# A change to a kernel

A Trainium2 kernel in raw Bass. Each change is traced through the code before it is run; then its result is given, and at the end why.

## The inputs

From the reference program:

~~~python
kernel_name = 'mk_gnn_resnorm_d4_gnn_r8_05caa0'
~~~

The reference program's inputs, by name, type and shape:

~~~text
x: float32 [6250, 96]
src: int32 [200000]
dst: int32 [200000]
edge_attr_96: float32 [200000, 96]
L0_gnn_W: float32 [96, 96]
L0_gnn_att_src: float32 [4, 24]
L0_gnn_att_dst: float32 [4, 24]
L0_gnn_bias: float32 [96]
L0_gnn_gamma: float32 [96]
L0_gnn_beta: float32 [96]
L1_gnn_weight: float32 [96, 96]
L1_gnn_bias: float32 [96]
L2_gnn_Wq: float32 [96, 96]
L2_gnn_bq: float32 [96]
L2_gnn_Wk: float32 [96, 96]
L2_gnn_bk: float32 [96]
L2_gnn_We: float32 [96, 96]
L2_gnn_be: float32 [96]
L2_gnn_Wv: float32 [96, 96]
L2_gnn_bv: float32 [96]
L3_gnn_W1: float32 [96, 96]
L3_gnn_b1: float32 [96]
L3_gnn_W2: float32 [96, 96]
L3_gnn_b2: float32 [96]
~~~

## The kernel

This version passes the check below. Parts that the changes do not touch are left out, as marked.

~~~python
from contextlib import ExitStack
import concourse.bass as bass
from concourse import mybir
P = 128
NODES = 6250
EDGES = 200000
D = 96
NB = -(-NODES // P)
TAIL = NODES - (NB - 1) * P
GROUP = 4
GROUPS = 4
BODY = GROUP * GROUPS
EDGE_TILES = -(-EDGES // P)
STEPS = -(-(EDGE_TILES + NB - 1) // BODY) * BODY
ITERS = STEPS // BODY
TILES = STEPS
REACHED = STEPS - NB + 1
NSC = -(-STEPS // P)
PITCH = 104
H0, C0 = 4, 24
H2, C2 = 8, 12
PARTS0 = 3 * 2 * H0
T0 = D + H0
NO_NODE = 60000
PB = 7
PROJ_ITERS = NB // PB
TILE_ROWS = TILES // 16
E0, E1 = 1, GROUP - 1
BIG = 1000.0
F32 = mybir.dt.float32
BF16 = mybir.dt.bfloat16
I32 = mybir.dt.int32
ALU = mybir.AluOpType
ACT = mybir.ActivationFunctionType
AX = mybir.AxisListType.X
RMAX = bass.bass_isa.ReduceOp.max
VECTORS = ["L0_gnn_att_src", "L0_gnn_att_dst", "L0_gnn_bias", "L0_gnn_gamma", "L0_gnn_beta",
           "L3_gnn_b1", "L3_gnn_b2"]
HALVES = ((0, NB // 2 + 1), (NB // 2 + 1, NB))
assert TILES % 16 == 0 and PROJ_ITERS * PB == NB and TILES * P >= EDGES
def gnn_stack(nc, ins, out):
    with ExitStack() as ctx:
        def sb(name, shape, dt=F32):
            return ctx.enter_context(nc.sbuf_tensor(name, shape, dt))
        def sem(name):
            return ctx.enter_context(nc.semaphore(name))
        def sems(name, n):
            return [sem(f"{name}{i}") for i in range(n)]
        table = [nc.dram_tensor(f"table{i}", [NB * P, w], F32).ap() for i, w in enumerate([T0, D, 2 * D, D, D])]
        eproj = nc.dram_tensor("eproj", [TILES * P, D], F32).ap()
        row_dram = nc.dram_tensor("row_dram", [2, NSC * P], I32).ap()
        xres = sb("xres", [P, NB, D])
# ... lines 53 to 56 left out
        tab = sb("tab", [P, NB * 2 * D])
        tmp = sb("tmp", [P, NB, D])
        accv = acc[:, :].rearrange("p (w c) -> p w c", w=NB)
        tab96 = tab[:, 0:NB * D].rearrange("p (w c) -> p w c", w=NB)
# ... lines 61 to 63 left out
        heads = sb("heads", [P, 2, NB * H2])
        mean, var, std, rstd = (node[:, i, :] for i in range(4))
        in_deg, out_deg, ci, cj, dinv, lone, dtmp = (node[:, i, :] for i in range(4, 11))
        gmax = sb("gmax", [P, 2, H0])
        WORDS = 3
# ... lines 69 to 87 left out
        vrow = {n: vecs[:, i, :] for i, n in enumerate(VECTORS)}
        cols = sb("cols", [P, GROUPS, GROUP, WORDS], I32)
        dcol, locol, hicol = (cols[:, :, :, :].bitcast(BF16)[:, :, :, c] for c in (2, 3, 4))
        gath = sb("gath", [P, BODY, 2 * D])
# ... lines 92 to 99 left out
        def behind(n):
            at[0] += n
            return tab[:, at[0] - n:at[0]]
# ... lines 103 to 110 left out
        ps = ctx.enter_context(nc.psum_tensor("ps", [P, 8, 512], F32))
# ... lines 112 to 120 left out
        s_ready = sem("s_ready")
        s_table = sem("s_table")
# ... lines 123 to 135 left out
        logits = sems("logits", GROUPS)
# ... lines 137 to 145 left out
        eout_ready = sems("eout_ready", GROUPS)
        estored = sems("estored", GROUPS)
        add_link = sems("add_link", BODY)
        link = [sems(f"link{q}_", 4) for q in range(GROUPS)]
        pool_step = sem("pool_step")
        proj_staged = sem("proj_staged")
        proj_turned = sems("proj_turned", 2)
        proj_sb = sems("proj_sb", 2)
        proj_done = sems("proj_done", PB)
        proj_out = sems("proj_out", PB)
        def bc(ap, n):
            return ap.unsqueeze(len(ap.shape)).broadcast_to(list(ap.shape) + [n])
        def mid(ap, n):
            return ap.unsqueeze(1).broadcast_to([ap.shape[0], n] + list(ap.shape[1:]))
        step_col = dtmp[:, 0:NSC]
# ... lines 161 to 178 left out
        def load_blocks(engine, s):
            return nc.values_load_multi_w_load_instructions(
                wrow[0:1, bass.ds(s, GROUP)], engines=[engine], min_val=0, max_val=(NB - 1) * PITCH,
                skip_runtime_bounds_check_because="the setup writes at most (NB - 1) * PITCH")[1]
        block = ctx.enter_context(nc.Block())
        @block.sync
        def _(sp):
            sp.dma_start(tmp[0:TILE_ROWS, 0:16 * P // D + 1, :].rearrange("p a b -> p (a b)")[:, 0:16 * P].bitcast(I32),
                         ins["dst"].rearrange("(p t) -> p t", p=TILE_ROWS)).then_inc(s_load_dst, 16)
            xv = ins["x"][0:(NB - 1) * P, :].rearrange("(w p) c -> p w c", p=P)
            sp.wait_ge(s_const, 1)
            sp.dma_start(xres[:, 0:NB - 1, :], xv).then_inc(s_load, 16)
            sp.dma_start(xres[0:TAIL, NB - 1, :], ins["x"][(NB - 1) * P:, :]).then_inc(s_load, 16)
            for t, n in ((w0, "L0_gnn_W"), (w1, "L1_gnn_weight"), (w3a, "L3_gnn_W1"), (w3b, "L3_gnn_W2"), (we, "L2_gnn_We")):
                sp.dma_start(t[0:D, 0:D], ins[n]).then_inc(s_load, 16)
# ... lines 194 to 198 left out
            for n in VECTORS:
                v = ins[n]
                v = v.rearrange("h c -> (h c)") if len(v.shape) == 2 else v
                sp.dma_start(vrow[n], v.partition_broadcast(P)).then_inc(s_load, 16)
            sp.wait_ge(s_eidx, 1)
            for i in range(2):
# ... lines 205 to 208 left out
                sp.dma_start(r[:, 0:STEPS], row_dram[i:i + 1, 0:STEPS]).then_inc(s_wrap, 16)
                sp.dma_start(r[:, STEPS:], row_dram[i:i + 1, 0:BODY]).then_inc(s_wrap, 16)
            def store_table(i, view):
                sp.wait_ge(s_ready, READY[f"table{i}"])
                sp.dma_start(table[i].rearrange("(w p) c -> p w c", p=P), view).then_inc(s_table, 16)
            attr = ins["edge_attr_96"].rearrange("(t p) c -> p t c", p=P)
            proj = eproj.rearrange("(t p) c -> p t c", p=P)
            def load_attributes(q, first, n):
                sp.dma_start(eattr[:, q * GROUP:q * GROUP + n, :], attr[:, bass.ds(first, n), :]).then_inc(ein[q], 16)
            def store_projected(q, i, first, n):
                sp.wait_ge(eout_ready[q], i)
                sp.dma_start(proj[:, bass.ds(first, n), :], eout[:, q, 0:n, :]).then_inc(estored[q], 16)
            for q in range(GROUPS):
                sp.sem_inc(estored[q], 16)
# ... lines 223 to 232 left out
                sp.wait_ge(eturned[q], ITERS)
                load_attributes(q, base + q * E1, E1)
                store_projected(q, ITERS, base - (GROUPS - q) * E0, E0)
            store_table(1, tab96)
            with sp.Fori(1, ITERS, 1) as k:
                i = sp.snap(k + ITERS)
                for q in range(GROUPS):
# ... lines 240 to 248 left out
            def load_projected(s, q):
                at = nc.values_load_multi_w_load_instructions(
                    erow[0:1, bass.ds(s + q * GROUP, GROUP)], engines=[mybir.EngineType.SP], min_val=0,
                    max_val=(REACHED - 1) * P, skip_runtime_bounds_check_because="the setup writes at most (REACHED - 1) * P")[1]
                for j in range(GROUP):
                    sp.dma_start(eattr[:, q * GROUP + j, :], eproj[bass.ds(at[j], P), :]).then_inc(
                        eloaded[q], 16)
            for q in range(GROUPS):
                load_projected(0, q)
            with sp.Fori(1, ITERS, 1) as k:
                for q in range(GROUPS):
                    sp.wait_ge(link[q][1], k + ITERS)
                    load_projected(k * BODY, q)
            store_table(3, tab96)
            store_table(4, tab96)
            for h, (a, b) in enumerate(HALVES):
                sp.wait_ge(s_ready, READY[f"out{h}"])
                z = min(b, NB - 1)
                sp.dma_start(out[a * P:z * P, :].rearrange("(w p) c -> p w c", p=P), xres[:, a:z, :]).then_inc(s_out, 16)
            sp.dma_start(out[(NB - 1) * P:, :], xres[0:TAIL, NB - 1, :]).then_inc(s_out, 16)
            sp.wait_ge(s_table, 16 * 5)
            sp.wait_ge(s_out, 48)
        @block.gpsimd
        def _(pool):
            g = nc.gpsimd
            g.memset(xres[:, NB - 1, :], 0.0).then_inc(s_const, 1)
            g.memset(ones[:, :], 1.0).then_inc(s_const, 1)
            g.memset(zero_bf[:, :], 0.0).then_inc(s_const, 1)
            g.memset(eps[:, :], 1e-5).then_inc(s_const, 1)
            g.iota(iota[:, :], [[1, P]], base=0, channel_multiplier=0, allow_small_or_imprecise_dtypes=True).then_inc(s_const, 1)
            g.iota(iota_hi[:, :], [[1, NB]], base=0, channel_multiplier=0, allow_small_or_imprecise_dtypes=True).then_inc(s_const, 1)
            g.iota(step_col, [[P, NSC]], base=0, channel_multiplier=1, allow_small_or_imprecise_dtypes=True).then_inc(s_const, 1)
            g.iota(block_end, [[P, NB]], base=P, channel_multiplier=0, allow_small_or_imprecise_dtypes=True).then_inc(s_const, 1)
            pool.wait_ge(s_const, 8)
            g.affine_select(out=ident[:, :], in_=ones[:, :], compare_op=ALU.is_equal, fill=0.0, base=0,
                            pattern=[[-1, P]], channel_multiplier=1).then_inc(s_const, 1)
            pool.wait_ge(s_const, 9)
            g.tensor_copy(ident_bf[:, :], ident[:, :]).then_inc(s_const, 1)
            pool.wait_ge(s_eidx, 1)
            for c in range(NSC):
                for arr, n in ((steps_src, "src"), (steps_dst, "dst")):
                    pool.indirect_dma_start(arr[:, c, :], None, ins[n].rearrange("(t e) -> t e", e=P),
                                            bass.IndirectOffsetOnAxis(ap=tile_idx[:, c:c + 1], axis=0)).then_inc(s_steps, 16)
            pool.wait_ge(s_ready, READY["gmax"])
            g.partition_all_reduce(gmax[:, 1, :], gmax[:, 0, :], P, RMAX).then_inc(s_gmax, 1)
            def gather_pass(number, width):
                pool.wait_ge(s_table, 16 * (number + 1))
                with pool.Fori(number * ITERS, (number + 1) * ITERS, 1) as i:
                    for q in range(GROUPS):
                        pool.wait_ge(idx_ready[q], i + 1)
                        pool.sem_inc(pool_step, 1)
                        for j in range(GROUP):
                            slot = q * GROUP + j
                            pool.indirect_dma_start(
                                gath[:, slot, 0:width], None, table[number],
                                bass.IndirectOffsetOnAxis(ap=cols[:, q, j, 0:1], axis=0)).then_inc(gathered[q], 16)
            for number, width in enumerate([T0, D, 2 * D, D, D]):
                if number == 2:
                    pool.wait_ge(s_ready, READY["project1"])
                    g.memset(acc[:, :], 0.0).then_inc(s_clear, 1)
                gather_pass(number, width)
        @block.tensor
        def _(pe):
# ... lines 312 to 314 left out
            mm(ps[:, 0, 0:NB], ones[0:TILE_ROWS, :], tile_last[0:TILE_ROWS, :], start=True, stop=True).then_inc(s_setup_pe, 1)
            def project(call, weights, width, k=D):
                with pe.Fori(call * PROJ_ITERS, (call + 1) * PROJ_ITERS, 1) as i:
                    pe.wait_ge(proj_staged, i + 1)
                    for half, blocks in enumerate((range(0, 4), range(4, PB))):
                        pe.wait_ge(proj_sb[half], i + 1)
                        for b in blocks:
                            t = nc.tensor.transpose(ps[0:D, half, b % 4 * P:b % 4 * P + P],
                                                    staged[:, b, :], ident[:, :])
                        t.then_inc(proj_turned[half], 1)
                    for b in range(PB):
                        if b % 4 == 0:
                            pe.wait_ge(proj_sb[b // 4], i + 2)
                        pe.wait_ge(proj_out[b], i + 1)
                        if b == 0:
                            pe.wait_ge(proj_out[PB - 1], i + 1)
                        if b == PB - 1:
                            pe.wait_ge(proj_out[0], i + 2)
                        mm(ps[:, 2 + b % 6, 0:width], xt[0:k, b, :], weights[0:k, 0:width],
                           start=True, stop=True).then_inc(proj_done[b], 1)
# ... lines 335 to 343 left out
            def block_regs(s):
                return load_blocks(mybir.EngineType.PE, s)
            def turn(q, i, j):
                pe.wait_ge(onehot_ready[q], i + 1)
                for t in range(GROUP):
                    m = nc.tensor.transpose(ps[:, 0, :].bitcast(BF16)[:, t * P:t * P + P], onehot[:, q, t, :], ident_bf[:, :])
                m.then_inc(turned[q], 1)
            def spread_parts(q, j, s):
                w = block_regs(s)
                pe.wait_ge(turned_sb[q], j + 1)
                for t in range(GROUP):
                    m = mm(ps[:, 1 + q % 2, t * PARTS0:(t + 1) * PARTS0], onehot_t[:, t, :],
                           qparts[0][:, bass.ds(w[t], PARTS0)], start=True, stop=True)
                m.then_inc(spread[q], 1)
            def spread_rows(q, j, s):
                bank, width = 2 + q % 2, D
                w = block_regs(s)
                pe.wait_ge(turned_sb[q], j + 1)
                for t in range(GROUP):
                    for n, part in enumerate(qparts):
                        m = mm(ps[:, bank, t * width:(t + 1) * width], onehot_t[:, t, :], part[:, bass.ds(w[t], width)],
                               start=(n == 0), stop=(n == len(qparts) - 1))
                m.then_inc(spread[q], 1)
            def sums(q, i, width, source):
                pe.wait_ge(onehot_f_ready[q], i + 1)
                for t in range(GROUP):
                    m = mm(ps[:, 6 + q % 2, t * PITCH:t * PITCH + width], onehot_f[:, q, t, :], source(t),
                           start=True, stop=True)
                m.then_inc(summed[q], 1)
            def turn_attributes(q, i, n):
                pe.wait_ge(ein[q], i * 16 + 16)
                for t in range(n):
                    m = nc.tensor.transpose(ps[0:D, 4, t * P:t * P + P], eattr[:, q * GROUP + t, :], ident[:, :])
                m.then_inc(eturned[q], 1)
            def project_attributes(q, i, n):
                pe.wait_ge(eturned_sb[q], i + 1)
                for t in range(n):
                    m = mm(ps[:, 5, t * D:(t + 1) * D], eattr_t[:, t, :], we[:, :], start=True, stop=True)
                m.then_inc(eprojected[q], 1)
# ... lines 383 to 385 left out
            def count_sources(q, i):
                pe.wait_ge(histo[q], i + 1)
                for t in range(GROUP):
                    mm(ps[:, 3, 0:NB], src_lo[:, q % 2, t, :], src_hi[:, q % 2, t, :], start=False, stop=False,
                       skip_group_check=True)
# ... lines 391 to 414 left out
            def linear_pass(number, n):
                with pe.Fori(number * ITERS, (number + 1) * ITERS, 1) as i:
                    g = pe.snap((i + 1) * (16 * GROUP))
                    for q in range(GROUPS):
                        if n:
                            turn_attributes(q, i, n)
                        pe.wait_ge(onehot_f_ready[q], i + 1)
                        pe.wait_ge(added[(q + 2) % GROUPS], i + 1)
                        pe.wait_ge(gathered[q], g)
                        for t in range(GROUP):
                            m = mm(ps[:, 6 + q % 2, t * PITCH:t * PITCH + D], onehot_f[:, q, t, :],
                                   gath[:, q * GROUP + t, 0:D], start=True, stop=True)
                        m.then_inc(summed[q], 1)
                        if n:
                            project_attributes(q, i, n)
# ... lines 430 to 433 left out
            def slot2(q, i, j, now, last=False):
                n = 1 if q >= 2 else 0
                c = (q + 2) % GROUPS
                if not (last and q >= 2):
                    turn(c, i + n, j + n)
                pe.wait_ge(msgs[q], j + 1)
                sums(q, i, D + H2, lambda t: msg[:, q, t, 0:D + H2])
                if not (last and q >= 2):
                    spread_rows(c, j + n, now + n * BODY + c * GROUP)
# ... lines 443 to 457 left out
        def _(act):
            for s in proj_sb:
                act.sem_inc(s, 1)
            act.wait_ge(s_const, 10)
            def project(call):
                act.wait_ge(s_ready, READY[f"project{call}"])
                source = (xres, tmp, xres, xres, tmp)[call][:, :, :].rearrange("p w c -> p (w c)")
                with act.Fori(call * PROJ_ITERS, (call + 1) * PROJ_ITERS, 1) as i:
                    nc.scalar.activation(staged[:, :, :].rearrange("p b c -> p (b c)"),
                                         source[:, bass.ds((i - call * PROJ_ITERS) * PB * D, PB * D)],
                                         ACT.Relu if call == 4 else ACT.Copy).then_inc(proj_staged, 1)
                    for half, (a, b) in enumerate(((0, 4), (4, PB))):
                        act.wait_ge(proj_turned[half], i + 1)
                        nc.scalar.activation(xt[0:D, a:b, :], ps[0:D, half, 0:(b - a) * P].rearrange("p (b c) -> p b c", c=P),
                                             ACT.Copy).then_inc(proj_sb[half], 1)
            def whole(need, out_, in_, func, **kw):
                act.wait_ge(s_ready, READY[need])
                nc.scalar.activation(out_, in_, func, **kw).then_inc(s_act, 1)
            def norm_roots(name):
                for h, (a, b) in enumerate(HALVES):
                    whole(f"{name}_sq{h}", tab96[:, a:b, :], tmp[:, a:b, :], ACT.Square)
                whole(f"{name}_var", std, var, ACT.Sqrt, bias=eps[:, 0:1], scale=1.0 / D)
            def copy_turned(q, j):
                act.wait_ge(turned[q], j + 1)
                nc.scalar.activation(onehot_t[:, :, :], ps[:, 0, :].bitcast(BF16)[:, 0:GROUP * P].rearrange(
                    "p (j e) -> p j e", j=GROUP), ACT.Copy).then_inc(turned_sb[q], 1)
            def widen(q, i):
                act.wait_ge(onehot_ready[q], i + 1)
                nc.scalar.activation(onehot_f[:, q, :, :], onehot[:, q, :, :], ACT.Copy).then_inc(onehot_f_ready[q], 1)
            def exp_logits(q, j, heads_):
                act.wait_ge(logits[q], j + 1)
                nc.scalar.activation(msg[:, q, :, D:D + heads_], logit[:, q % 2, :, 0:heads_], ACT.Exp).then_inc(exps[q], 1)
            def copy_attributes(q, i, n):
                act.wait_ge(eturned[q], i + 1)
                nc.scalar.activation(eattr_t[0:D, 0:n, :], ps[0:D, 4, 0:n * P].rearrange("p (j e) -> p j e", j=n),
                                     ACT.Copy).then_inc(eturned_sb[q], 1)
            def copy_projected(q, i, n):
                act.wait_ge(eprojected[q], i + 1)
                act.wait_ge(estored[q], i * 16 + 16)
                nc.scalar.activation(eout[:, q, 0:n, :], ps[:, 5, 0:n * D].rearrange("p (j c) -> p j c", j=n),
                                     ACT.Copy).then_inc(eout_ready[q], 1)
            project(0)
            whole("self", accv[:, :, D:D + H0], accv[:, :, D:D + H0], ACT.Exp)
            def slot0(q, i, last=False):
                b, ib = (q + 1, i) if q < 3 else (0, i + 1)
                c, ic = (q + 2, i) if q < 2 else (q - 2, i + 1)
                if not (last and q >= 2):
                    copy_turned(c, ic)
                if not (last and q == 3):
                    exp_logits(b, ib, H0)
                if not (last and q >= 2):
                    widen(c, ic)
                copy_projected(q, i, E0)
                if not (last and q == 3):
                    copy_attributes(b, ib, E0)
# ... lines 513 to 536 left out
            def slot2(q, i, j, last=False):
                n = 1 if q >= 2 else 0
                c = (q + 2) % GROUPS
                if not (last and q >= 2):
                    copy_turned(c, j + n)
                if not (last and q == 3):
                    exp_logits((q + 1) % GROUPS, j + (1 if q == 3 else 0), H2)
                if not (last and q >= 2):
                    widen(c, i + n)
# ... lines 546 to 565 left out
        def _(dve):
# ... lines 567 to 569 left out
            def chain(ins):
                links[0] += 1
                ins.then_inc(chain_dve, 1)
                dve.wait_ge(chain_dve, links[0])
            def ready(name):
                told[0] += 1
                assert READY[name] == told[0], name
                dve.sem_inc(s_ready, 1)
            def await_act(name):
                dve.wait_ge(s_act, ACT_DONE[name])
            def copy_columns(q, s):
                v.tensor_copy(cols[:, q, :, :], steps[:, bass.ds(s, GROUP), :]).then_inc(idx_ready[q], 1)
            def make_onehot(q, t):
                o = v.tensor_scalar(onehot[:, q, t, :], iota[:, :], dcol[:, q, t:t + 1], None, ALU.is_equal)
                if t == GROUP - 1:
                    o.then_inc(onehot_ready[q], 1)
            def turn_over(q, i, s, nxt):
                w = load_blocks(mybir.EngineType.DVE, s)
                dve.wait_ge(summed[q], i + 1)
                copy_columns(q, nxt)
                return w
            def add(q, t, i, w, width):
                if t:
                    dve.wait_ge(add_link[q * GROUP + t], i + 1)
                elif q:
                    dve.wait_ge(added[q - 1], i + (1 if q - 1 < 2 else 2))
                else:
                    dve.wait_ge(added[GROUPS - 1], i + 1)
                a = v.tensor_tensor(acc[:, bass.ds(w[t], width)], acc[:, bass.ds(w[t], width)],
                                    ps[:, 6 + q % 2, t * PITCH:t * PITCH + width], ALU.add)
                a.then_inc(added[q] if t == GROUP - 1 else add_link[q * GROUP + t + 1], 1)
            def add_and_refill(q, i, s, nxt, width):
                w = turn_over(q, i, s, nxt)
                for t in range(GROUP):
                    add(q, t, i, w, width)
                    if t == 0:
                        dve.wait_ge(idx_ready[q], i + 2)
                    make_onehot(q, t)
            def project(call, take):
                with dve.Fori(call * PROJ_ITERS, (call + 1) * PROJ_ITERS, 1) as i:
                    first = dve.snap(i * PB - call * NB)
                    for b in range(PB):
                        dve.wait_ge(proj_done[b], i + 1)
                        take(first + b, ps[:, 2 + b % 6, :]).then_inc(proj_out[b], 1)
                for b in range(PB):
                    dve.wait_ge(proj_out[b], (call + 1) * PROJ_ITERS + 1)
            def norm(name, src, dst, told_of=()):
                chain(v.tensor_reduce(mean, src, AX, ALU.add))
                chain(v.tensor_scalar(mean, mean, 1.0 / D, None, ALU.mult))
                for h, (a, b) in enumerate(HALVES):
                    chain(v.tensor_tensor(tmp[:, a:b, :], src[:, a:b, :], bc(mean[:, a:b], D), ALU.subtract))
                    ready(f"{name}_sq{h}")
                for h, (a, b) in enumerate(HALVES):
                    await_act(f"{name}_sq{h}")
                    chain(v.tensor_reduce(var[:, a:b], tab96[:, a:b, :], AX, ALU.add))
                ready(f"{name}_var")
                await_act(f"{name}_var")
                chain(v.reciprocal(rstd, std))
                for h, (a, b) in enumerate(HALVES if told_of else ((0, NB),)):
                    chain(v.tensor_tensor(dst[:, a:b, :], tmp[:, a:b, :], bc(rstd[:, a:b], D), ALU.mult))
                    if told_of:
                        ready(told_of[h])
            def split(x, parts):
                for n, part in enumerate(parts):
                    chain(v.tensor_copy(part, x))
                    if n < 2:
                        chain(v.tensor_tensor(x, x, part, ALU.subtract))
            xres_flat = xres[:, :, :].rearrange("p w c -> p (w c)")
            tmp_flat = tmp[:, :, :].rearrange("p w c -> p (w c)")
            def ones_row():
                chain(v.memset(xt[D:D + 1, :, :], 1.0))
# ... lines 641 to 644 left out
            R = TILE_ROWS
# ... lines 646 to 669 left out
            def take0(b, p):
                v.tensor_copy(tab[:, bass.ds(b * T0, T0)], p[:, 0:T0])
                return v.tensor_copy(there_flat[:, bass.ds(b * (2 * H0), H0)], p[:, T0:T0 + H0])
            project(0, take0)
            a_src, a_dst, guard = tab100[:, :, D:T0], there[:, :, 0:H0], there[:, :, H0:]
            chain(v.tensor_reduce(gmax[:, 0, :], a_src.rearrange("p w h -> p h w"), AX, ALU.max))
            ready("table0")
            ready("gmax")
            dve.wait_ge(s_steps, 16 * 2 * NSC)
            chain(v.tensor_copy(f_src, steps_src))
# ... lines 680 to 691 left out
            for k, dst in enumerate((src_s, drel_s, lo_s, hi_s)):
                for c in range(NSC):
                    n = k * NSC + c
                    m = min(P, STEPS - c * P)
                    dve.wait_ge(s_setup_pe, 2 + n)
                    v.tensor_copy(dst[:, c * P:c * P + m], ps[:, n % 8, 0:m]).then_inc(s_setup_dve, 1)
            dve.wait_ge(s_setup_dve, 2 + 4 * NSC)
            chain(v.tensor_copy(steps[:, STEPS:, :], steps[:, 0:BODY, :]))
# ... lines 700 to 709 left out
            hv = heads[:, 0, 0:NB * H0].rearrange("p (w h) -> p w h", w=NB)
            ex_self = accv[:, :, D:D + H0]
            dve.wait_ge(s_gmax, 1)
            chain(v.tensor_tensor(hv, a_dst, mid(gmax[:, 1, :], NB), ALU.add))
            chain(v.scalar_tensor_tensor(out=guard, in0=hv, scalar=0.2, in1=hv, op0=ALU.mult, op1=ALU.max))
            chain(v.tensor_tensor(hv, a_src, a_dst, ALU.add))
            chain(v.scalar_tensor_tensor(out=hv, in0=hv, scalar=0.2, in1=hv, op0=ALU.mult, op1=ALU.max))
            chain(v.tensor_tensor(hv, hv, guard, ALU.subtract))
            chain(v.tensor_scalar(ex_self, hv, 0.0, None, ALU.min))
            ready("self")
            await_act("self")
            chain(v.tensor_tensor(accv[:, :, 0:D].rearrange("p w (h c) -> p w h c", h=H0),
# ... lines 722 to 725 left out
            def messages(q, j, h, c, at):
                dve.wait_ge(exps[q], j + 1)
                v.tensor_tensor(msg[:, q, :, 0:D].rearrange("p j (h c) -> p j h c", h=h),
                                gath[:, q * GROUP:(q + 1) * GROUP, at:at + D].rearrange("p j (h c) -> p j h c", h=h),
                                bc(msg[:, q, :, D:D + h], c), ALU.mult).then_inc(msgs[q], 1)
            def body0(i, first):
                g = (i + 1) * (16 * GROUP) if first else dve.snap((i + 1) * (16 * GROUP))
                now = i * BODY if first else dve.snap(i * BODY)
                prev = None if first else dve.snap(i - 1)
                for q in range(GROUPS):
# ... lines 736 to 742 left out
                    dve.wait_ge(spread[q], i + 1)
                    parts = ps[:, 1 + q % 2, 0:GROUP * PARTS0].rearrange("p (j k c) -> p j c k", j=GROUP, k=3)
                    dst = dvals[:, q % 2, :, :]
                    v.tensor_reduce(dst, parts, AX, ALU.add).then_inc(link[q][3], 1)
                    if old:
                        dve.wait_ge(idx_ready[p], pi + 2)
                        make_onehot(p, 0)
                    dve.wait_ge(link[q][3], i + 1)
                    lg = logit[:, q % 2, :, 0:H0]
                    v.tensor_tensor(lg, gath[:, q * GROUP:(q + 1) * GROUP, D:D + H0], dst[:, :, 0:H0], ALU.add).then_inc(link[q][0], 1)
                    if old:
                        add(p, 0, pi, w, width)
                    dve.wait_ge(link[q][0], i + 1)
                    v.scalar_tensor_tensor(out=lg, in0=lg, scalar=0.2, in1=lg, op0=ALU.mult, op1=ALU.max).then_inc(link[q][1], 1)
                    if old:
                        make_onehot(p, 1)
                    dve.wait_ge(link[q][1], i + 1)
                    v.tensor_tensor(lg, lg, dst[:, :, H0:2 * H0], ALU.subtract).then_inc(link[q][2], 1)
                    if old:
                        add(p, 1, pi, w, width)
                    dve.wait_ge(link[q][2], i + 1)
                    v.tensor_scalar(lg, lg, 0.0, None, ALU.min).then_inc(logits[q], 1)
                    for t in range(GROUP):
                        v.tensor_scalar(src_lo[:, q % 2, t, :], iota[:, :], locol[:, q, t:t + 1], None, ALU.is_equal)
                        if old and t % 2 == 0:
                            make_onehot(p, 2 + t // 2)
                            add(p, 2 + t // 2, pi, w, width)
                    v.tensor_tensor(src_hi[:, q % 2, :, :], mid(iota_hi[:, :], GROUP),
                                    bc(hicol[:, q, :], NB), ALU.is_equal).then_inc(histo[q], 1)
                    messages(q, i, H0, C0, 0)
            def last_groups(i, now, width):
                for q in (2, 3):
                    add_and_refill(q, i, now + q * GROUP, now + BODY + q * GROUP, width)
# ... lines 776 to 778 left out
            last_groups(ITERS - 1, (ITERS - 1) * BODY, D + H0 + 1)
            def pass_done(number):
                dve.wait_ge(added[GROUPS - 1], (number + 1) * ITERS + 1)
            pass_done(0)
            chain(v.tensor_scalar(hv, ex_self, 1e-16, None, ALU.add))
# ... lines 784 to 799 left out
            ready("roots")
            await_act("roots")
            chain(v.reciprocal(node[:, 6:9, :], node[:, 6:9, :]))
            def linear_pass(number):
                with dve.Fori(number * ITERS, (number + 1) * ITERS, 1) as i:
                    now = dve.snap((i - number * ITERS) * BODY)
                    nxt = dve.snap(now + BODY)
                    for q in range(GROUPS):
                        add_and_refill(q, i, now + q * GROUP, nxt + q * GROUP, D)
                pass_done(number)
            chain(v.tensor_tensor(tab96, xres[:, :, :], bc(ci, D), ALU.mult))
            ready("table1")
            chain(v.tensor_tensor(accv[:, :, 0:D], xres[:, :, :], bc(lone, D), ALU.mult))
            linear_pass(1)
            chain(v.tensor_tensor(tmp[:, :, :], accv[:, :, 0:D], bc(cj, D), ALU.mult))
            ones_row()
            ready("project1")
            project(1, lambda b, p: v.tensor_tensor(
                xres_flat[:, bass.ds(b * D, D)], xres_flat[:, bass.ds(b * D, D)], p[:, 0:D], ALU.add))
            norm("n2", xres[:, :, :], xres[:, :, :])
            ready("project2")
            for q in range(GROUPS):
                dve.wait_ge(estored[q], 2 * ITERS * 16 + 16)
            def take2(b, p):
                v.tensor_copy(tab[:, bass.ds(b * (2 * D), 2 * D)], p[:, D:3 * D])
                return v.tensor_scalar(tmp_flat[:, bass.ds(b * D, D)], p[:, 0:D], float(C2) ** -0.5, None, ALU.mult)
            project(2, take2)
            ready("table2")
            split(tmp[:, :, :], [part[:, :, 0:D] for part in qpart_v])
            dve.wait_ge(s_clear, 1)
            ready("pass2")
            def body2(i, first):
                keep = (lambda x: x) if first else dve.snap
                j = keep(i - ITERS)
# ... lines 834 to 838 left out
                for q in range(GROUPS):
# ... lines 840 to 846 left out
                    at_dst = ps[:, 2 + q % 2, 0:GROUP * D].rearrange("p (j c) -> p j c", j=GROUP)
                    v.tensor_tensor(prod[:, :, :], gath[:, q * GROUP:(q + 1) * GROUP, 0:D], at_dst, ALU.mult).then_inc(link[q][0], 1)
                    if old:
                        add(p, 0, pi, w, width)
# ... lines 851 to 856 left out
                    lg = logit[:, q % 2, :, 0:H2]
                    v.tensor_reduce(lg, prod[:, :, :].rearrange("p j (h c) -> p j h c", h=H2), AX, ALU.add).then_inc(link[q][2], 1)
                    if old:
                        add(p, 2, pi, w, width)
                    dve.wait_ge(link[q][2], j + 1)
                    v.tensor_scalar(lg, lg, 5.0, -5.0, ALU.min, ALU.max).then_inc(logits[q], 1)
                    if old:
                        dve.wait_ge(idx_ready[p], pi + 2)
# ... lines 865 to 877 left out
            chain(v.reciprocal(zv, zv))
            chain(v.tensor_tensor(by_head2, accv[:, :, 0:D].rearrange("p w (h c) -> p w h c", h=H2), bc(zv, C2), ALU.mult))
            chain(v.tensor_tensor(xres[:, :, :], xres[:, :, :], tmp[:, :, :], ALU.add))
            norm("n3", xres[:, :, :], xres[:, :, :])
            ready("project3")
            for number, bias in ((3, "L3_gnn_b1"), (4, "L3_gnn_b2")):
                project(number, lambda b, p: v.tensor_scalar(
                    tab[:, bass.ds(b * D, D)], p[:, 0:D], dinv[:, bass.ds(b, 1)], None, ALU.mult))
                ready(f"table{number}")
                await_act(f"table{number}")
                linear_pass(number)
                chain(v.tensor_tensor(tmp[:, :, :], accv[:, :, 0:D], bc(dinv, D), ALU.mult))
                chain(v.tensor_tensor(tmp[:, :, :], tmp[:, :, :], mid(vrow[bias], NB), ALU.add))
                if number == 3:
                    ready("project4")
            chain(v.tensor_tensor(xres[:, :, :], xres[:, :, :], tmp[:, :, :], ALU.add))
            norm("n4", xres[:, :, :], xres[:, :, :], ("out0", "out1"))
LOADS = 15 + len(VECTORS)
def _norm(name):
    return [f"{name}_sq0", f"{name}_sq1", f"{name}_var"]
READY = {n: i + 1 for i, n in enumerate(
    ["project0", "table0", "gmax", "self", "pass0", *_norm("n0"), *_norm("n1"), "roots",
     "table1", "project1", *_norm("n2"),
     "project2", "table2", "pass2", *_norm("n3"),
     "project3", "table3", "project4", "table4", *_norm("n4"), "out0", "out1"])}
ACT_DONE = {n: i + 1 for i, n in enumerate(
    n for n in READY if n in ("self", "roots", "table3", "table4") or n.endswith(("_sq0", "_sq1", "_var")))}
EDGE_INS = {"src": 0, "dst": NO_NODE, "edge_attr_96": 0.0}
def kernel(**inputs):
    import numpy as _np
    import concourse.bacc as _bacc
    from concourse.bass_utils import run_bass_kernel_spmd as _run
    nc = _bacc.Bacc("TRN2", target_bir_lowering=False, num_devices=1)
    arrays, aps = {}, {}
    for name, a in inputs.items():
        a = _np.ascontiguousarray(a)
        if name in EDGE_INS:
            whole = _np.full((TILES * P,) + a.shape[1:], EDGE_INS[name], a.dtype)
            whole[:EDGES] = a
            a = whole
        arrays[f"in_{name}"] = a
        aps[name] = nc.dram_tensor(f"in_{name}", a.shape, mybir.dt.from_np(a.dtype), kind="ExternalInput").ap()
    out = nc.dram_tensor("out_x", (NODES, D), F32, kind="ExternalOutput").ap()
    gnn_stack(nc, aps, out)
    r = _run(nc, [arrays], core_ids=[0])
    return r.results[0]["out_x"]
~~~

## The check

Each version is built for the chip and then run in the instruction-level simulator with its race detector on. The run must end, and the outputs must be finite and agree with the reference within bounds. A version can fail by a data race, a semaphore race, a deadlock, NaN or inf, wrong values, a read of memory that it has not written, or a refusal by the build. The simulator fills memory that was never written with NaN and refuses most reads of bytes that still belong to an earlier tile.

## Change 1, to the kernel above

~~~diff
--- before.py
+++ after.py
@@ -27,6 +27,8 @@
 TILE_ROWS = TILES // 16
 E0, E1 = 1, GROUP - 1
 BIG = 1000.0
+SLOPE = 0.2
+WINDOW = 60.0
 F32 = mybir.dt.float32
 BF16 = mybir.dt.bfloat16
 I32 = mybir.dt.int32
@@ -146,8 +148,10 @@
         eout_ready = sems("eout_ready", GROUPS)
         estored = sems("estored", GROUPS)
         add_link = sems("add_link", BODY)
-        link = [sems(f"link{q}_", 4) for q in range(GROUPS)]
+        link = [sems(f"link{q}_", 3) for q in range(GROUPS)]
         pool_step = sem("pool_step")
+        proj_source = sem("proj_source")
+        scaled = sem("scaled")
         proj_staged = sem("proj_staged")
         proj_turned = sems("proj_turned", 2)
         proj_sb = sems("proj_sb", 2)
@@ -209,8 +213,10 @@
                 sp.dma_start(r[:, 0:STEPS], row_dram[i:i + 1, 0:STEPS]).then_inc(s_wrap, 16)
                 sp.dma_start(r[:, STEPS:], row_dram[i:i + 1, 0:BODY]).then_inc(s_wrap, 16)
             def store_table(i, view):
-                sp.wait_ge(s_ready, READY[f"table{i}"])
-                sp.dma_start(table[i].rearrange("(w p) c -> p w c", p=P), view).then_inc(s_table, 16)
+                dram = table[i].rearrange("(w p) c -> p w c", p=P)
+                for c in range(PROJ_ITERS):
+                    sp.wait_ge(proj_out[PB - 1], i * PROJ_ITERS + c + 2)
+                    sp.dma_start(dram[:, c * PB:(c + 1) * PB, :], view[:, c * PB:(c + 1) * PB, :]).then_inc(s_table, 16)
             attr = ins["edge_attr_96"].rearrange("(t p) c -> p t c", p=P)
             proj = eproj.rearrange("(t p) c -> p t c", p=P)
             def load_attributes(q, first, n):
@@ -233,7 +239,9 @@
                 sp.wait_ge(eturned[q], ITERS)
                 load_attributes(q, base + q * E1, E1)
                 store_projected(q, ITERS, base - (GROUPS - q) * E0, E0)
-            store_table(1, tab96)
+            for h, (a, b) in enumerate(HALVES):
+                sp.wait_ge(s_ready, READY[f"table1_{h}"])
+                sp.dma_start(table[1].rearrange("(w p) c -> p w c", p=P)[:, a:b, :], tab96[:, a:b, :]).then_inc(s_table, 16)
             with sp.Fori(1, ITERS, 1) as k:
                 i = sp.snap(k + ITERS)
                 for q in range(GROUPS):
@@ -266,7 +274,7 @@
                 z = min(b, NB - 1)
                 sp.dma_start(out[a * P:z * P, :].rearrange("(w p) c -> p w c", p=P), xres[:, a:z, :]).then_inc(s_out, 16)
             sp.dma_start(out[(NB - 1) * P:, :], xres[0:TAIL, NB - 1, :]).then_inc(s_out, 16)
-            sp.wait_ge(s_table, 16 * 5)
+            sp.wait_ge(s_table, TABLE_STORED[-1])
             sp.wait_ge(s_out, 48)
         @block.gpsimd
         def _(pool):
@@ -292,7 +300,7 @@
             pool.wait_ge(s_ready, READY["gmax"])
             g.partition_all_reduce(gmax[:, 1, :], gmax[:, 0, :], P, RMAX).then_inc(s_gmax, 1)
             def gather_pass(number, width):
-                pool.wait_ge(s_table, 16 * (number + 1))
+                pool.wait_ge(s_table, TABLE_STORED[number])
                 with pool.Fori(number * ITERS, (number + 1) * ITERS, 1) as i:
                     for q in range(GROUPS):
                         pool.wait_ge(idx_ready[q], i + 1)
@@ -304,7 +312,7 @@
                                 bass.IndirectOffsetOnAxis(ap=cols[:, q, j, 0:1], axis=0)).then_inc(gathered[q], 16)
             for number, width in enumerate([T0, D, 2 * D, D, D]):
                 if number == 2:
-                    pool.wait_ge(s_ready, READY["project1"])
+                    pool.wait_ge(proj_source, PROJ_ITERS)
                     g.memset(acc[:, :], 0.0).then_inc(s_clear, 1)
                 gather_pass(number, width)
         @block.tensor
@@ -460,9 +468,12 @@
                 act.sem_inc(s, 1)
             act.wait_ge(s_const, 10)
             def project(call):
-                act.wait_ge(s_ready, READY[f"project{call}"])
+                if call == 0:
+                    act.wait_ge(s_ready, READY["project0"])
                 source = (xres, tmp, xres, xres, tmp)[call][:, :, :].rearrange("p w c -> p (w c)")
                 with act.Fori(call * PROJ_ITERS, (call + 1) * PROJ_ITERS, 1) as i:
+                    if call:
+                        act.wait_ge(proj_source, i - (PROJ_ITERS - 1))
                     nc.scalar.activation(staged[:, :, :].rearrange("p b c -> p (b c)"),
                                          source[:, bass.ds((i - call * PROJ_ITERS) * PB * D, PB * D)],
                                          ACT.Relu if call == 4 else ACT.Copy).then_inc(proj_staged, 1)
@@ -605,12 +616,21 @@
                     if t == 0:
                         dve.wait_ge(idx_ready[q], i + 2)
                     make_onehot(q, t)
-            def project(call, take):
-                with dve.Fori(call * PROJ_ITERS, (call + 1) * PROJ_ITERS, 1) as i:
-                    first = dve.snap(i * PB - call * NB)
+            def chunk(c):
+                return bass.ds(c * PB, PB)
+            def project(call, take, produce=None):
+                def take_chunk(i, first):
                     for b in range(PB):
                         dve.wait_ge(proj_done[b], i + 1)
                         take(first + b, ps[:, 2 + b % 6, :]).then_inc(proj_out[b], 1)
+                if produce:
+                    produce(0).then_inc(proj_source, 1)
+                with dve.Fori(call * PROJ_ITERS, (call + 1) * PROJ_ITERS - 1, 1) as i:
+                    first = dve.snap(i * PB - call * NB)
+                    if produce:
+                        produce(i - (call * PROJ_ITERS - 1)).then_inc(proj_source, 1)
+                    take_chunk(i, first)
+                take_chunk((call + 1) * PROJ_ITERS - 1, NB - PB)
                 for b in range(PB):
                     dve.wait_ge(proj_out[b], (call + 1) * PROJ_ITERS + 1)
             def norm(name, src, dst, told_of=()):
@@ -625,6 +645,8 @@
                 ready(f"{name}_var")
                 await_act(f"{name}_var")
                 chain(v.reciprocal(rstd, std))
+                if dst is None:
+                    return
                 for h, (a, b) in enumerate(HALVES if told_of else ((0, NB),)):
                     chain(v.tensor_tensor(dst[:, a:b, :], tmp[:, a:b, :], bc(rstd[:, a:b], D), ALU.mult))
                     if told_of:
@@ -673,7 +695,6 @@
             project(0, take0)
             a_src, a_dst, guard = tab100[:, :, D:T0], there[:, :, 0:H0], there[:, :, H0:]
             chain(v.tensor_reduce(gmax[:, 0, :], a_src.rearrange("p w h -> p h w"), AX, ALU.max))
-            ready("table0")
             ready("gmax")
             dve.wait_ge(s_steps, 16 * 2 * NSC)
             chain(v.tensor_copy(f_src, steps_src))
@@ -710,12 +731,13 @@
             hv = heads[:, 0, 0:NB * H0].rearrange("p (w h) -> p w h", w=NB)
             ex_self = accv[:, :, D:D + H0]
             dve.wait_ge(s_gmax, 1)
-            chain(v.tensor_tensor(hv, a_dst, mid(gmax[:, 1, :], NB), ALU.add))
-            chain(v.scalar_tensor_tensor(out=guard, in0=hv, scalar=0.2, in1=hv, op0=ALU.mult, op1=ALU.max))
+            bound = heads[:, 1, 0:NB * H0].rearrange("p (w h) -> p w h", w=NB)
+            chain(v.tensor_tensor(bound, a_dst, mid(gmax[:, 1, :], NB), ALU.add))
+            chain(v.scalar_tensor_tensor(out=bound, in0=bound, scalar=SLOPE, in1=bound, op0=ALU.mult, op1=ALU.max))
             chain(v.tensor_tensor(hv, a_src, a_dst, ALU.add))
-            chain(v.scalar_tensor_tensor(out=hv, in0=hv, scalar=0.2, in1=hv, op0=ALU.mult, op1=ALU.max))
-            chain(v.tensor_tensor(hv, hv, guard, ALU.subtract))
-            chain(v.tensor_scalar(ex_self, hv, 0.0, None, ALU.min))
+            chain(v.scalar_tensor_tensor(out=hv, in0=hv, scalar=SLOPE, in1=hv, op0=ALU.mult, op1=ALU.max))
+            chain(v.scalar_tensor_tensor(out=guard, in0=bound, scalar=-WINDOW, in1=hv, op0=ALU.add, op1=ALU.max))
+            chain(v.tensor_tensor(ex_self, hv, guard, ALU.subtract))
             ready("self")
             await_act("self")
             chain(v.tensor_tensor(accv[:, :, 0:D].rearrange("p w (h c) -> p w h c", h=H0),
@@ -743,25 +765,23 @@
                     dve.wait_ge(spread[q], i + 1)
                     parts = ps[:, 1 + q % 2, 0:GROUP * PARTS0].rearrange("p (j k c) -> p j c k", j=GROUP, k=3)
                     dst = dvals[:, q % 2, :, :]
-                    v.tensor_reduce(dst, parts, AX, ALU.add).then_inc(link[q][3], 1)
+                    v.tensor_reduce(dst, parts, AX, ALU.add).then_inc(link[q][0], 1)
                     if old:
                         dve.wait_ge(idx_ready[p], pi + 2)
                         make_onehot(p, 0)
-                    dve.wait_ge(link[q][3], i + 1)
+                    dve.wait_ge(link[q][0], i + 1)
                     lg = logit[:, q % 2, :, 0:H0]
-                    v.tensor_tensor(lg, gath[:, q * GROUP:(q + 1) * GROUP, D:D + H0], dst[:, :, 0:H0], ALU.add).then_inc(link[q][0], 1)
+                    v.tensor_tensor(lg, gath[:, q * GROUP:(q + 1) * GROUP, D:D + H0], dst[:, :, 0:H0], ALU.add).then_inc(link[q][1], 1)
                     if old:
                         add(p, 0, pi, w, width)
-                    dve.wait_ge(link[q][0], i + 1)
-                    v.scalar_tensor_tensor(out=lg, in0=lg, scalar=0.2, in1=lg, op0=ALU.mult, op1=ALU.max).then_inc(link[q][1], 1)
+                    dve.wait_ge(link[q][1], i + 1)
+                    v.scalar_tensor_tensor(out=lg, in0=lg, scalar=SLOPE, in1=lg, op0=ALU.mult, op1=ALU.max).then_inc(link[q][2], 1)
                     if old:
                         make_onehot(p, 1)
-                    dve.wait_ge(link[q][1], i + 1)
-                    v.tensor_tensor(lg, lg, dst[:, :, H0:2 * H0], ALU.subtract).then_inc(link[q][2], 1)
+                    dve.wait_ge(link[q][2], i + 1)
+                    v.tensor_tensor(lg, lg, dst[:, :, H0:2 * H0], ALU.subtract).then_inc(logits[q], 1)
                     if old:
                         add(p, 1, pi, w, width)
-                    dve.wait_ge(link[q][2], i + 1)
-                    v.tensor_scalar(lg, lg, 0.0, None, ALU.min).then_inc(logits[q], 1)
                     for t in range(GROUP):
                         v.tensor_scalar(src_lo[:, q % 2, t, :], iota[:, :], locol[:, q, t:t + 1], None, ALU.is_equal)
                         if old and t % 2 == 0:
@@ -807,24 +827,24 @@
                     for q in range(GROUPS):
                         add_and_refill(q, i, now + q * GROUP, nxt + q * GROUP, D)
                 pass_done(number)
-            chain(v.tensor_tensor(tab96, xres[:, :, :], bc(ci, D), ALU.mult))
-            ready("table1")
+            for h, (a, b) in enumerate(HALVES):
+                chain(v.tensor_tensor(tab96[:, a:b, :], xres[:, a:b, :], bc(ci[:, a:b], D), ALU.mult))
+                ready(f"table1_{h}")
             chain(v.tensor_tensor(accv[:, :, 0:D], xres[:, :, :], bc(lone, D), ALU.mult))
             linear_pass(1)
-            chain(v.tensor_tensor(tmp[:, :, :], accv[:, :, 0:D], bc(cj, D), ALU.mult))
             ones_row()
-            ready("project1")
             project(1, lambda b, p: v.tensor_tensor(
-                xres_flat[:, bass.ds(b * D, D)], xres_flat[:, bass.ds(b * D, D)], p[:, 0:D], ALU.add))
-            norm("n2", xres[:, :, :], xres[:, :, :])
-            ready("project2")
+                        xres_flat[:, bass.ds(b * D, D)], xres_flat[:, bass.ds(b * D, D)], p[:, 0:D], ALU.add),
+                    lambda c: v.tensor_tensor(tmp[:, chunk(c), :], accv[:, chunk(c), 0:D], bc(cj[:, chunk(c)], D), ALU.mult))
+            norm("n2", xres[:, :, :], None)
+            def normed(c):
+                return v.tensor_tensor(xres[:, chunk(c), :], tmp[:, chunk(c), :], bc(rstd[:, chunk(c)], D), ALU.mult)
             for q in range(GROUPS):
                 dve.wait_ge(estored[q], 2 * ITERS * 16 + 16)
             def take2(b, p):
                 v.tensor_copy(tab[:, bass.ds(b * (2 * D), 2 * D)], p[:, D:3 * D])
                 return v.tensor_scalar(tmp_flat[:, bass.ds(b * D, D)], p[:, 0:D], float(C2) ** -0.5, None, ALU.mult)
-            project(2, take2)
-            ready("table2")
+            project(2, take2, normed)
             split(tmp[:, :, :], [part[:, :, 0:D] for part in qpart_v])
             dve.wait_ge(s_clear, 1)
             ready("pass2")
@@ -878,30 +898,30 @@
             chain(v.reciprocal(zv, zv))
             chain(v.tensor_tensor(by_head2, accv[:, :, 0:D].rearrange("p w (h c) -> p w h c", h=H2), bc(zv, C2), ALU.mult))
             chain(v.tensor_tensor(xres[:, :, :], xres[:, :, :], tmp[:, :, :], ALU.add))
-            norm("n3", xres[:, :, :], xres[:, :, :])
-            ready("project3")
-            for number, bias in ((3, "L3_gnn_b1"), (4, "L3_gnn_b2")):
+            norm("n3", xres[:, :, :], None)
+            def hidden(c):
+                v.tensor_tensor(tmp[:, chunk(c), :], accv[:, chunk(c), 0:D], bc(dinv[:, chunk(c)], D), ALU.mult).then_inc(scaled, 1)
+                dve.wait_ge(scaled, c + 1)
+                return v.tensor_tensor(tmp[:, chunk(c), :], tmp[:, chunk(c), :], mid(vrow["L3_gnn_b1"], PB), ALU.add)
+            for number, source in ((3, normed), (4, hidden)):
                 project(number, lambda b, p: v.tensor_scalar(
-                    tab[:, bass.ds(b * D, D)], p[:, 0:D], dinv[:, bass.ds(b, 1)], None, ALU.mult))
+                    tab[:, bass.ds(b * D, D)], p[:, 0:D], dinv[:, bass.ds(b, 1)], None, ALU.mult), source)
                 ready(f"table{number}")
                 await_act(f"table{number}")
                 linear_pass(number)
-                chain(v.tensor_tensor(tmp[:, :, :], accv[:, :, 0:D], bc(dinv, D), ALU.mult))
-                chain(v.tensor_tensor(tmp[:, :, :], tmp[:, :, :], mid(vrow[bias], NB), ALU.add))
-                if number == 3:
-                    ready("project4")
+            chain(v.tensor_tensor(tmp[:, :, :], accv[:, :, 0:D], bc(dinv, D), ALU.mult))
+            chain(v.tensor_tensor(tmp[:, :, :], tmp[:, :, :], mid(vrow["L3_gnn_b2"], NB), ALU.add))
             chain(v.tensor_tensor(xres[:, :, :], xres[:, :, :], tmp[:, :, :], ALU.add))
             norm("n4", xres[:, :, :], xres[:, :, :], ("out0", "out1"))
 LOADS = 15 + len(VECTORS)
 def _norm(name):
     return [f"{name}_sq0", f"{name}_sq1", f"{name}_var"]
 READY = {n: i + 1 for i, n in enumerate(
-    ["project0", "table0", "gmax", "self", "pass0", *_norm("n0"), *_norm("n1"), "roots",
-     "table1", "project1", *_norm("n2"),
-     "project2", "table2", "pass2", *_norm("n3"),
-     "project3", "table3", "project4", "table4", *_norm("n4"), "out0", "out1"])}
+    ["project0", "gmax", "self", "pass0", *_norm("n0"), *_norm("n1"), "roots",
+     "table1_0", "table1_1", *_norm("n2"), "pass2", *_norm("n3"), "table3", "table4", *_norm("n4"), "out0", "out1"])}
 ACT_DONE = {n: i + 1 for i, n in enumerate(
     n for n in READY if n in ("self", "roots", "table3", "table4") or n.endswith(("_sq0", "_sq1", "_var")))}
+TABLE_STORED = [16 * sum((PROJ_ITERS, len(HALVES), PROJ_ITERS, PROJ_ITERS, PROJ_ITERS)[:i + 1]) for i in range(5)]
 EDGE_INS = {"src": 0, "dst": NO_NODE, "edge_attr_96": 0.0}
 def kernel(**inputs):
     import numpy as _np
~~~

### Trace

1. The diff, in order.
 - Constants `SLOPE` and `WINDOW` are added.
 - `link` shrinks from 4 to 3 per group; semaphores `proj_source` and `scaled` are new.
 - `store_table` becomes 7 DMAs of 7 blocks each, gated by `proj_out[PB-1]`; table 1 becomes two half stores gated by `table1_0` and `table1_1`.
 - `s_table` waits use `TABLE_STORED`; the pool's clear of `acc` waits on `proj_source`.
 - ACT `project` waits on `proj_source` per chunk for calls 1 to 4.
 - DVE `project` gets `produce`, runs 6 loop trips and peels the last one.
 - `norm` may return before its final multiply.
 - `guard` and `ex_self` are computed differently; `bound` lives in `heads[:, 1]`.
 - body0 renumbers its links and drops the `min`.
 - Projections 1 to 4 take producers; `READY` loses names.

2. Semaphore levels for table stores. NB = 49, PB = 7, PROJ_ITERS = 7. The PE waits `proj_out[b], i + 1` before trip 0, and DVE ends with `(call + 1) * PROJ_ITERS + 1`, so each `proj_out` begins at 1; the line that sets it is left out. After chunk c of call i, `proj_out[6]` is 7i + c + 2. Table 0: c=0 waits 2, c=6 waits 8. Table 2: 16 to 22. Table 4: 30 to 36, and the final total is 36. The numbers match exactly.

3. Does `proj_out[6]` cover the whole chunk's bytes? It is incremented by the last instruction of block 6. Blocks 0 to 5, and `take0`'s un-incremented copy into `tab`, are earlier on DVE. The Trainium skill's TensorE page describes DVE as strict FIFO, and the SBUF latency and DRAIN text on VectorE has the next op start only once the pipe has emptied. Its warning concerns a following DVE op reading without a semaphore; here the reader is a DMA behind a completion increment of a later instruction. Chunk c is `tab` blocks 7c..7c+6, and DVE then writes only blocks from 7(c+1) on. Disjoint.

4. Could `tab` be overwritten while a chunk store is in flight? After table 0, table 1's product rewrites `tab96`; that follows pass 0, whose gathers follow `s_table >= 112`. After table 1, ACT's n2 squares follow pass 1, behind 144. After table 2, n3 squares follow pass 2, behind 256. Project 4 follows pass 3, behind 368. `TABLE_STORED` = 16·(7, 9, 16, 23, 30) = 112, 144, 256, 368, 480. Each wait equals the sum of every DMA issued by then, and the next table's DMAs depend on the pass that this wait opens, so no later DMA can fill the count. The danger of two DMAs sharing one semaphore, which the skill's DMA page warns of, needs an intermediate value; none is used.

5. `proj_source` by hand. Call 1: `produce(0)` gives 1, ACT at i=7 waits 7-6 = 1. DVE trip i=7 calls `produce(7 - 6)` = chunk 1, value 2; trip i=12 calls chunk 6, value 7; peeled trip i=13 takes with `first` = 42. ACT at i=13 waits 7. Call 2: ACT i=14 waits 8, the first increment of that call. Call 4: i=28 waits 22, i=34 waits 28 = 4·7. DVE waits `proj_done >= i+1` only after producing chunk i+1, so ACT always has its input. No cycle. Call 0 has no producer and keeps `project0`.

6. Memory in each pipelined projection.
 - Call 1: DVE writes `tmp` chunk c+1 while ACT reads chunk c; takes write `xres`. Disjoint.
 - Call 2: `normed` reads `tmp` chunk c+1 and writes `xres` c+1; `take2` writes `tmp` chunk c. Is chunk c's read in `normed(c)` over? Its completion raised `proj_source`, ACT staged it, the PE multiplied, and DVE waited on `proj_done`. Ordered.
 - Call 3: `tmp` is read, `xres` written, takes go to `tab`.
 - Call 4: `hidden` writes `tmp` from `accv`, then waits `scaled >= c+1` (1..7, single use) before the in-place add. The read-after-write is fenced.
 `rstd` comes from a chained `reciprocal`, and `cj` and `dinv` are finished earlier. Later whole-tile reads of `xres` follow `proj_done` of the last chunk, which depends on the last producer.

7. Removed waits. `project1` also covered `ones_row` and the `acc` clear. `ones_row()` is chained before `produce(0)`, so the PE's reads of row 96 of `xt` come after. The pool's `proj_source >= 7` means chunk 6 has finished reading `accv`, earlier chunks before it; takes of call 1 do not touch `acc`. For call 4, ACT's writing of `accv` after `table4` (lines left out) follows DVE's last `proj_out` waits, hence after all `hidden` reads.

8. Dynamic slices. `chunk(c)` gives offset 7c, at most 42, with 7 blocks, ending at 49. Middle-dimension `bass.ds` already occurs in `steps[:, bass.ds(s, GROUP), :]`. `bc` of [P,7] yields [P,7,96]; `mid(..., PB)` yields [P,7,96]. In the peeled trip all offsets are integers: `dinv[:, bass.ds(48, 1)]` is the last, in range. PSUM banks `2 + b % 6` and PE guards are unchanged; b=0 and b=6 share bank 2 and both cross waits remain.

9. READY order. DVE tells gmax, self, pass0, n0, n1, roots, table1_0, table1_1, n2, pass2, n3, table3, table4, n4, out0, out1 after project0; the list agrees. ACT_DONE keeps its relative order. Printed code has no remaining lookup of `table0`, `table1`, `project1..4` or `table2`; unseen lines are not guessed.

10. body0's links. reduce → link0 → add → link1 → leaky → link2 → subtract → `logits`. Every dependent pair has a wait. After pass 0 each of the three stands at ITERS, so body2's `j + 1` with j = i - ITERS, and SP's `link[q][1], k + ITERS`, meet the same levels. The printed code has no use of `link[q][3]` left. The body2 lines between are left out.

11. Numerics. `guard` = max(bound - 60, hv), and ex_self = hv - guard ≤ 0. For an edge, logit ≤ bound because `gmax` covers all sources, so logit - guard ≤ 60 and exp ≤ about 1.1e26, finite in fp32 even after weighting and summing. The shift cancels in the softmax; the self term is normally 1, so the denominator stays far above 1e-16. What of edges outside the tile's block or padded with `NO_NODE`? Their one-hot is zero, so dst terms are 0 and the value is exp(leaky(a_src)) without the clamp: overflow would need a_src above 88, unlikely for normalised projections. Multiplied by a zero one-hot it vanishes. `guard` is read only after its chained write, `bound` is written first in `heads[:, 1]`, and both operands are SBUF fp32.

12. Weighing. No certain fault was found. The riskiest new access is the chunk store reading `tab` behind only `proj_out[PB-1]`, closed by `sp.wait_ge(proj_out[PB - 1], i * PROJ_ITERS + c + 2)` together with DVE order. Next is `take2` writing over `tmp` beside `normed`, closed by the `proj_done` wait. Remaining doubt lies in unseen lines and the unclamped exponent. A pass is expected.

Verdict before the run: it passes the check (chance of passing: 85 in 100).

### Result

The version passed the check.

## Why change 1 passed

A near version deadlocked:

~~~text
DeadlockException: Deadlock detected!
simulate(): machine quiescent with 8 timeline(s) still parked — deadlock:
  Core 0: DVE waits for an instruction of its own.
  The program has branches, so an instruction said to be still to come may never run.
  Core 0: DVE is stuck at I-4522 (TensorScalarPtr, kernel.py:882): link0_2 (Sem215) is 1 and must be >= 102. DVE I-4704 (TensorReduce, kernel.py:878) would add 1, but comes 67 instructions after this wait, on the same engine.
[cut]
~~~

From that version to this one:

~~~diff
--- before.py
+++ after.py
@@ -149,5 +149,5 @@
         estored = sems("estored", GROUPS)
         add_link = sems("add_link", BODY)
-        link = [sems(f"link{q}_", 4) for q in range(GROUPS)]
+        link = [sems(f"link{q}_", 3) for q in range(GROUPS)]
         pool_step = sem("pool_step")
         proj_source = sem("proj_source")
@@ -766,18 +766,18 @@
                     parts = ps[:, 1 + q % 2, 0:GROUP * PARTS0].rearrange("p (j k c) -> p j c k", j=GROUP, k=3)
                     dst = dvals[:, q % 2, :, :]
-                    v.tensor_reduce(dst, parts, AX, ALU.add).then_inc(link[q][3], 1)
+                    v.tensor_reduce(dst, parts, AX, ALU.add).then_inc(link[q][0], 1)
                     if old:
                         dve.wait_ge(idx_ready[p], pi + 2)
                         make_onehot(p, 0)
-                    dve.wait_ge(link[q][3], i + 1)
+                    dve.wait_ge(link[q][0], i + 1)
                     lg = logit[:, q % 2, :, 0:H0]
-                    v.tensor_tensor(lg, gath[:, q * GROUP:(q + 1) * GROUP, D:D + H0], dst[:, :, 0:H0], ALU.add).then_inc(link[q][0], 1)
+                    v.tensor_tensor(lg, gath[:, q * GROUP:(q + 1) * GROUP, D:D + H0], dst[:, :, 0:H0], ALU.add).then_inc(link[q][1], 1)
                     if old:
                         add(p, 0, pi, w, width)
-                    dve.wait_ge(link[q][0], i + 1)
-                    v.scalar_tensor_tensor(out=lg, in0=lg, scalar=SLOPE, in1=lg, op0=ALU.mult, op1=ALU.max).then_inc(link[q][1], 1)
+                    dve.wait_ge(link[q][1], i + 1)
+                    v.scalar_tensor_tensor(out=lg, in0=lg, scalar=SLOPE, in1=lg, op0=ALU.mult, op1=ALU.max).then_inc(link[q][2], 1)
                     if old:
                         make_onehot(p, 1)
-                    dve.wait_ge(link[q][1], i + 1)
+                    dve.wait_ge(link[q][2], i + 1)
                     v.tensor_tensor(lg, lg, dst[:, :, H0:2 * H0], ALU.subtract).then_inc(logits[q], 1)
                     if old:
~~~

The easiest place to break was the links' running totals across two passes. STEPS is 1616 and BODY is 16, so ITERS is 101. Pass 2 starts at i = 202, where `j = keep(i - ITERS)` gives j = 101. Its first `dve.wait_ge(link[q][2], j + 1)` therefore asks for 102, which counts on 101 increments left by body0.

The removed `min` was the op before which `link[q][2]` was waited, and the subtract now raises `logits[q]`. The passing version moves the chain down one place: the reduce raises `link[q][0]`, the add raises `link[q][1]`, and the SLOPE op raises `link[q][2]`. Each of the three then stands at 101 after pass 0, and `sems(f"link{q}_", 3)` has no idle member.

The near version kept the reduce on `link[q][3]`, the add on `link[q][0]` and the SLOPE op on `link[q][1]`. Nothing in body0 raised `link[q][2]`. Its message says link0_2 is 1 and must be >= 102. The 1 is the first increment from body2's `v.tensor_reduce(lg, ...)`. The next such TensorReduce comes 67 instructions later on the same engine, so DVE waits for itself.

The rule, from the code and the message: a wait on a running total needs every earlier pass that its value counts to supply its share.

The trace in hindsight. The forecast was right. Step 10 decided it: three links at ITERS after pass 0 meet body2's `j + 1`, which is 102 at the first trip. It rests on body2 and body0 lines that are partly left out; the printed `link[q][2]` lines suffice for that link, while body2's increments of `link[q][1]` are unseen.

Step 3 is false where it has "the next op start only once the pipe has emptied": the skill's VectorE page adds that an op that is not held starts earlier, and that the drain is no data-visibility fence.

The result settles, in the simulator only, the doubts about unseen lines and, for these inputs, about the unclamped exponent. Chip behaviour of the chunk stores was not run, and the values of `a_src` for these inputs are not printed.

To carry over. When an op is removed from a chain of semaphores that a later pass reuses with running totals, recount what each semaphore holds at the end of the first pass against the later pass's first wait.
